# A change to a kernel

A Trainium2 kernel in raw Bass. Each change is traced through the code before it is run; then its result is given, and at the end why.

## The inputs

From the reference program:

~~~python
kernel_name = 'mk_adj_seq_d4_adj_r2_72b908'
~~~

The reference program's inputs, by name, type and shape:

~~~text
x: float32 [32, 256, 256]
adj: int32 [32, 256, 256]
L0_gnn_ln1_g: float32 [256]
L0_gnn_ln1_b: float32 [256]
L0_gnn_ln2_g: float32 [256]
L0_gnn_ln2_b: float32 [256]
L0_gnn_wq: float32 [256, 256]
L0_gnn_bq: float32 [256]
L0_gnn_wk: float32 [256, 256]
L0_gnn_bk: float32 [256]
L0_gnn_wv: float32 [256, 256]
L0_gnn_bv: float32 [256]
L0_gnn_wo: float32 [256, 256]
L0_gnn_bo: float32 [256]
L0_gnn_w1: float32 [256, 1024]
L0_gnn_b1: float32 [1024]
L0_gnn_w2: float32 [1024, 256]
L0_gnn_b2: float32 [256]
L1_gnn_Wq: float32 [256, 256]
L1_gnn_bq: float32 [256]
L1_gnn_Wk: float32 [256, 256]
L1_gnn_bk: float32 [256]
L1_gnn_Wv: float32 [256, 256]
L1_gnn_bv: float32 [256]
L1_gnn_Wo: float32 [256, 256]
L1_gnn_bo: float32 [256]
L1_gnn_gamma: float32 [256]
L1_gnn_beta: float32 [256]
L2_gnn_Wq: float32 [256, 256]
L2_gnn_Wk: float32 [256, 256]
L2_gnn_Wv: float32 [256, 256]
L2_gnn_Wo: float32 [256, 256]
L2_gnn_bo: float32 [256]
L2_gnn_gamma: float32 [256]
L2_gnn_beta: float32 [256]
L3_gnn_Wd: float32 [256, 1024]
L3_gnn_bd: float32 [256]
L3_gnn_Wri: float32 [256, 256]
L3_gnn_bri: float32 [256]
L3_gnn_Wrh: float32 [256, 256]
L3_gnn_brh: float32 [256]
L3_gnn_Wzi: float32 [256, 256]
L3_gnn_bzi: float32 [256]
L3_gnn_Wzh: float32 [256, 256]
L3_gnn_bzh: float32 [256]
L3_gnn_Wni: float32 [256, 256]
L3_gnn_bni: float32 [256]
L3_gnn_Wnh: float32 [256, 256]
L3_gnn_bnh: float32 [256]
L3_gnn_gamma: float32 [256]
L3_gnn_beta: float32 [256]
~~~

## The kernel

This version passes the check below. Parts that the changes do not touch are left out, as marked.

~~~python
from contextlib import ExitStack
import numpy as np
import concourse.bass as bass
from concourse import mybir
F32 = mybir.dt.float32
F32R = mybir.dt.float32r
I32 = mybir.dt.int32
ALU = mybir.AluOpType
ACT = mybir.ActivationFunctionType
P = 128
D = 256
DC = D // P
RT = D // P
W = RT * D
H = 8
HD = D // H
HPC = P // HD
# ... lines 18 to 23 stand in the diff
AGG_EPS = 1e-8
GROUPS = [["q0", "k0", "v0", "o0"], ["w1"], ["w2"], ["q1", "k1", "v1", "o1"],
          ["wd"], ["ri", "rh", "zi", "zh"], ["ni", "nh"], ["q2T", "k2T", "v2T", "o2"]]
WIDE = {"w1": 8, "w2": 8, "wd": 8}
NBLOCK = 0
WAT = {}
# ... lines 30 to 33 left out
WAT["qk2"], WAT["vo2"] = NBLOCK, NBLOCK + DC
# ... lines 35 to 43 left out
def attention(s, a):
    steps = []
    for t in range(H + 2):
        if t < H:
            steps.append(("score", s, a, t))
        if 1 <= t <= H:
            steps.append(("turn_p", s, a, t - 1))
        if t >= 2:
# ... lines 52 to 78 stand in the diff
        if step != "*":
            out.append(step)
# ... lines 81 to 97 stand in the diff
        for step in BODY:
            self.rate[step[0]] = self.rate.get(step[0], 0) + 1
            self.rate[step[:2]] = self.rate.get(step[:2], 0) + 1
    def enter(self, step):
        for key in (step[0], step[:2]):
            self.here[key] = self.here.get(key, 0) + 1
# ... lines 104 to 110 left out
    def value(self, key, per, less):
        n = per * (self.base.get(key, 0) + self.here.get(key, 0)) - less
        if self.i is None or not self.rate.get(key):
            return n
        return self.i * (per * self.rate[key]) + n
def build(nc, x, adj, weights, cols, rows, out):
# ... lines 117 to 120 left out
    with ExitStack() as ctx:
        def sb(name, shape, dt=F32):
            return ctx.enter_context(nc.sbuf_tensor(name, shape, dt))
        def sem(name):
            return ctx.enter_context(nc.semaphore(name))
        WH = sb("WH", [P, NBLOCK, D], F32R)
        WL = sb("WL", [P, NBLOCK, D], F32R)
        colv = sb("colv", [P, NCOL])
# ... lines 129 to 135 stand in the diff
        ones_r = sb("ones_r", [P, P], F32R)
        vb = sb("vb", [P, DC, P])
        xin = sb("xin", [P, 2, RT, D])
        adjb = sb("adjb", [P, 2, RT, D], I32)
        nb = sb("nb", [P, 2, 2, W])
        res = sb("res", [P, 2, RT, D])
        y = sb("y", [P, 2, RT, D])
        nx = sb("nx", [P, 2, RT, D])
        qh = sb("qh", [P, 2, DC, D], F32R)
        ql = sb("ql", [P, 2, DC, D], F32R)
        kh = sb("kh", [P, 2, DC, D], F32R)
# ... lines 147 to 158 stand in the diff
        nmax2 = sb("nmax2", [P, RT])
        rsum2 = sb("rsum2", [P, RT])
        rec2 = sb("rec2", [P, RT])
        S = sb("S", [P, 2, RT, D])
        PT = sb("PT", [P, 2, DC, D])
        nmax = sb("nmax", [P, 2, RT])
        rsum = sb("rsum", [P, RT, H])
        rec = sb("rec", [P, RT, H])
        bank = ctx.enter_context(nc.psum_tensor("bank", [P, 8, W], F32))
        def halved(b):
            return bank[:, b, :].rearrange("p (c n) -> p c n", c=2)
        def flat(ap):
            return ap.rearrange("p a b -> p (a b)")
        def f32(ap):
            return ap.bitcast(F32)
        stage = nb[:, :, :, :].rearrange("p a b c -> p (a b c)")
        nbias = [[nb[:, s, a, :].rearrange("p (r k) -> p r k", r=RT) for a in range(2)] for s in range(2)]
# ... lines 176 to 181 stand in the diff
            n = FF // D if name == "w1" else 1
            a = WAT[name] + c * n
            return half[:, a:a + n, :].rearrange("p b d -> p (b d)")[:, lo:hi]
        def col(name, c=0):
            return colv[:, CAT[name] + c:CAT[name] + c + 1]
        def bcol(name, c=0):
# ... lines 188 to 190 left out
        s_ident0, s_ident, s_const = sem("s_ident0"), sem("s_ident"), sem("s_const")
# ... lines 192 to 197 left out
        stored = [sem("stored0"), sem("stored1")]
        prepped = sem("prepped")
        stat_ok = sem("stat_ok")
        mean_ok = sem("mean_ok")
        var_ok = sem("var_ok")
        rstd_ok = sem("rstd_ok")
        cent_ok = sem("cent_ok")
        norm_ok = sem("norm_ok")
        res_ok = sem("res_ok")
        turn_mm = sem("turn_mm")
        turn_hi, turn_lo = sem("turn_hi"), sem("turn_lo")
        qk_mm = sem("qk_mm")
        qk_hi, qk_lo = sem("qk_hi"), sem("qk_lo")
        v_mm, v_ok = sem("v_mm"), sem("v_ok")
# ... lines 212 to 222 left out
        a2_mm, a2_hi, a2_lo = sem("a2_mm"), sem("a2_hi"), sem("a2_lo")
        score2_mm = sem("score2_mm")
        score2_max, prob2_ok = sem("score2_max"), sem("prob2_ok")
        turn_p2_mm, turn_p2_ok = sem("turn_p2_mm"), sem("turn_p2_ok")
        z2_mm, rec2_ok, z2_ok = sem("z2_mm"), sem("rec2_ok"), sem("z2_ok")
# ... lines 228 to 234 stand in the diff
        relu_hi, relu_lo = sem("relu_hi"), sem("relu_lo")
        hid_mm, out_mm = sem("hid_mm"), sem("out_mm")
        gate_act = sem("gate_act")
        pre_ok = sem("pre_ok")
        cand_ok = sem("cand_ok")
        mix_ok = sem("mix_ok")
# ... lines 241 to 255 left out
            def wait(s, key, per=1, less=0, alone=False):
                ins = e.wait_ge(s, tally.value(key, per, less))
                if alone:
                    ins.then_inc(waited, 1)
            return wait
        def group_span(j):
            return WAT[GROUPS[j][0]], sum(WIDE.get(n, DC) for n in GROUPS[j])
        @block.sync
        def _(e):
# ... lines 265 to 268 left out
            at = 0
            for j, names in enumerate(GROUPS):
                n = sum(WIDE.get(m, DC) for m in names) * D
                if j >= 1:
                    e.wait_ge(s_wlo, j)
                e.dma_start(stage[:, 0:n], weights[:, at:at + n]).then_inc(s_staged, 16)
                at += n
            def load(s, ahead):
                g = s if t.i is None else t.i * 2 + (2 * ahead + s)
                if ahead:
                    wait(turn_hi, "turn", alone=True)
                    wait(res_ok, "residual", alone=True)
                    wait(adjT_mm, "turn_adj", alone=True)
                e.dma_start(xin[:, s, :, :], x_v[bass.ds(g, 1), :, :, :].rearrange("a p r d -> (a p) r d")).then_inc(x_in[s], 16)
                e.dma_start(adjb[:, s, :, :], adj_v[bass.ds(g, 1), :, :, :].rearrange("a p r d -> (a p) r d")).then_inc(adj_in[s], 16)
            def store(s):
                g = 2 * loops + s if t.i is None else t.i * 2 + s
                wait(norm_ok, "norm", 2, alone=True)
                e.dma_start(out_v[bass.ds(g, 1), :, :, :].rearrange("a p r d -> (a p) r d"), y[:, s, :, :]).then_inc(stored[s], 16)
            walk(e, t, {"load": load, "store": store})
            for s in range(2):
                wait(stored[s], ("store", s), 16)
        @block.gpsimd
        def _(e):
# ... lines 293 to 309 stand in the diff
                src, name = {"in": (xin, "bo0"), "mid": (y, "b2"), "x2": (y, "bo1"), "l1": (nx, "bo2")}[which]
                if which == "in":
                    wait(x_in[s], ("load", s), 16)
                    if t.i is not None:
                        wait(mix_ok, "gates", 4)
                elif which == "mid":
                    wait(proj_ok, "proj")
                elif which == "x2":
                    wait(sum_ok, "mlp_sum")
                else:
                    wait(norm_ok, "norm", 2)
                for r in range(RT):
                    op = e.tensor_tensor(res[:, s, r, :], src[:, s, r, :], row(name), ALU.add)
                op.then_inc(res_ok, 1)
            def high(slot, done):
                e.tensor_scalar(hh[:, slot, :], hf[:, slot, :], 1.0, 0.0, ALU.mult, ALU.add).then_inc(done, 1)
            def low(slot, done):
                e.tensor_tensor(hl[:, slot, :], hf[:, slot, :], f32(hh[:, slot, :]), ALU.subtract).then_inc(done, 1)
# ... lines 328 to 334 left out
            def hidden(s):
                wait(norm_ok, "norm", 2, alone=True)
                e.tensor_scalar(flat(hidh[s]), flat(nx[:, s, :, :]), 1.0, 0.0, ALU.mult, ALU.add).then_inc(hid_hi, 1)
            def agg(s, d):
                if d >= 2:
                    wait(wd_mm, "wd")
                wait(agg_ok, "agg", alone=True)
                high(d % 2, agg_hi)
                wait(agg_hi, "agg")
                low(d % 2, agg_lo)
            def relu(s):
                wait(relu_ok, "relu", 2, alone=True)
                high(0, relu_hi)
            walk(e, t, {"stats": stats, "residual": residual, "up": up, "hidden": hidden, "agg": agg,
                        "relu": relu})
        @block.scalar
        def _(e):
            t = Tally(loops)
            wait = waiter(e, t)
            for j in range(len(GROUPS) - 1):
# ... lines 355 to 358 left out
                e.activation(flat(WH[:, a:a + n, :]), stage[:, 0:n * D], ACT.Copy).then_inc(s_whi, 1)
            for j, name in enumerate(("qk2", "vo2")):
                e.wait_ge(s_prod, j + 1)
                e.activation(flat(WH[:, WAT[name]:WAT[name] + DC, :]), bank[:, 4 + j, :], ACT.Copy).then_inc(s_whi, 1)
            def copy(dst, src, done):
# ... lines 364 to 370 stand in the diff
                    for m in range(DC):
                        bc = bcol("q%d" % a, m) if n == 0 else (bcol("k0", m) if a == 0 else col("bk1", m))
                        e.activation(dst[:, s, m, :], halved(b)[:, m, :], ACT.Identity, bias=bc).then_inc(qk_hi, 1)
            def v(s, a):
                wait(v_mm, "v")
                copy(flat(V[:, s, :, :]), bank[:, 7, :], v_ok)
# ... lines 377 to 381 left out
            def turn_p(s, a, h):
# ... lines 383 to 385 left out
                copy(flat(PT[:, h % 2, :, :]), bank[:, 2, :], turn_p_ok)
            def up(s, j):
# ... lines 388 to 390 left out
                for f in range(2):
                    e.activation(hf[:, j % 2, f * D:f * D + D], halved(6 + j % 2)[:, f, :], ACT.Gelu,
                                 bias=bcol("b1", 2 * j + f)).then_inc(up_act, 1)
            def a2(s):
                wait(a2_mm, "a2")
                copy(flat(qh[:, s, :, :]), bank[:, 5, :], a2_hi)
            def score2(s):
                for r in range(RT):
                    wait(score2_max, "score2", 2, 1 - r)
                    e.activation(hf[:, 0, r * D:r * D + D], hf[:, 0, r * D:r * D + D], ACT.Exp, bias=nmax2[:, r:r + 1],
                                 scale=-1.0, accum_out=rsum2[:, r:r + 1]).then_inc(prob2_ok, 1)
            def turn_p2(s):
                wait(turn_p2_mm, "turn_p2")
                copy(hf[:, 1, :], bank[:, 7, :], turn_p2_ok)
# ... lines 405 to 417 stand in the diff
                for m in range(DC):
                    e.activation(res[:, s, m, :], halved(7)[:, m, :], ACT.Identity, bias=bcol("nh", m)).then_inc(gate_act, 1)
                wait(pre_ok, "gates", 2)
# ... lines 421 to 427 stand in the diff
            t = Tally(loops)
# ... lines 429 to 435 stand in the diff
            tsc(bias[:, BAT["r"]:BAT["r"] + 2 * DC], halves[:, :], 0.5, None, ALU.mult).then_inc(s_bias, 1)
            tsc(bias[:, BAT["nh"]:BAT["nh"] + DC], colv[:, CAT["bnh"]:CAT["bnh"] + DC], 0.5, None, ALU.mult).then_inc(s_bias, 1)
            tsc(bias[:, BAT["q1"]:BAT["q1"] + DC], colv[:, CAT["bq1"]:CAT["bq1"] + DC], -QSCALE, None, ALU.mult).then_inc(s_bias, 1)
            tsc(ones_r[:, :], ones[:, :], 1.0, None, ALU.mult).then_inc(s_bias, 1)
            def spread(src, n):
                for c in range(DC):
                    tsc(vb[:, c, :], ones[:, :], src(c), None, ALU.mult).then_inc(s_vb, 1)
            def scale(lo, n, by, const):
                part = stage[:, lo:lo + n]
                if by is None:
                    return tsc(part, part, const, None, ALU.mult)
                return tsc(part, part, by, const, ALU.mult, ALU.mult)
            def split_low(j, a, n, src):
                e.wait_ge(s_whi, j + 1)
                tt(flat(WL[:, a:a + n, :]), src, f32(flat(WH[:, a:a + n, :])), ALU.subtract).then_inc(s_wlo, 1)
            for j in range(len(GROUPS)):
                e.wait_ge(s_staged, 16 * (j + 1))
                if j == 0:
                    e.wait_ge(s_fold, 1)
                    for n, name in enumerate(("q0", "k0", "v0")):
                        tt(bias[:, BAT[name]:BAT[name] + DC], bank[:, 4, DC * n:DC * n + DC],
                           colv[:, CAT["b" + name]:CAT["b" + name] + DC], ALU.add).then_inc(s_bias, 1)
                    e.wait_ge(s_bias, 9)
                    tsc(bias[:, BAT["q0"]:BAT["q0"] + DC], bias[:, BAT["q0"]:BAT["q0"] + DC], -QSCALE, None, ALU.mult).then_inc(s_bias, 1)
                    spread(lambda c: bcol("v0", c), 0)
                    e.wait_ge(s_fold, 2)
                    tt(row("bo0"), bank[:, 5, 0:D], row("bo0"), ALU.add).then_inc(s_rowfix, 1)
# ... lines 463 to 466 left out
                elif j == 1:
                    e.wait_ge(s_fold, 3)
                    tt(bias[:, BAT["b1"]:BAT["b1"] + FF // P], bank[:, 6, 0:FF // P],
                       colv[:, CAT["b1"]:CAT["b1"] + FF // P], ALU.add).then_inc(s_bias, 1)
# ... lines 471 to 473 left out
                elif j == 3:
                    spread(lambda c: col("bv1", c), 1)
                    e.wait_ge(s_fold, 4)
                    tt(row("bo1"), bank[:, 7, 0:D], row("bo1"), ALU.add).then_inc(s_rowfix, 1)
                    scale(0, DC * D, None, -QSCALE).then_inc(s_scaled, 1)
                elif j == 6:
                    scale(DC * D, DC * D, None, 0.5).then_inc(s_scaled, 1)
                elif j == 7:
                    scale(0, DC * D, None, -1.0 / float(np.sqrt(D))).then_inc(s_scaled, 1)
                if j < len(GROUPS) - 1:
                    a, n = group_span(j)
                    split_low(j, a, n, stage[:, 0:n * D])
            for n, name in enumerate(("qk2", "vo2")):
                split_low(len(GROUPS) - 1 + n, WAT[name], DC, bank[:, 4 + n, :])
# ... lines 488 to 493 stand in the diff
                wait(prepped, "prep", 7, 6)
                stt(n0, f, -0.1, f, ALU.mult, ALU.mult).then_inc(prepped, 1)
                tsc(n1, f, 0.0, BIG, ALU.is_le, ALU.mult).then_inc(prepped, 1)
                wait(prepped, "prep", 7, 4)
                tt(n0, n0, n1, ALU.add).then_inc(prepped, 1)
                wait(prepped, "prep", 7, 3)
                tsc(n1, f, 0.0, BIG, ALU.is_equal, ALU.mult).then_inc(prepped, 1)
                wait(prepped, "prep", 7, 2)
                e.tensor_reduce(keep[:, s, :], nbias[s][1], mybir.AxisListType.X, ALU.min).then_inc(prepped, 1)
                wait(prepped, "prep", 7, 1)
                tsc(keep[:, s, :], keep[:, s, :], 1.0, None, ALU.is_lt).then_inc(prepped, 1)
            def stats(s, which):
                src = source(s, which)
                if which == "in":
                    wait(x_in[s], ("load", s), 16)
                elif which == "fin":
                    wait(back_mm, "turn_back")
                else:
                    wait(proj_ok, "proj")
                for r in range(RT):
                    e.bn_stats(st[:, r, :], src[:, r, :]).then_inc(stat_ok, 1)
# ... lines 515 to 520 stand in the diff
            def centre(s, which):
                src, dst = source(s, which), (y if which == "fin" else nx)
                for r in range(RT):
                    wait(mean_ok, "stats", 2, 1 - r)
# ... lines 525 to 532 stand in the diff
                            ALU.subtract, ALU.mult).then_inc(norm_ok, 1)
                    else:
                        dst = (y if which == "fin" else nx)[:, s, r, :]
                        wait(cent_ok, "centre", 2, 1 - r)
# ... lines 537 to 543 stand in the diff
                    for m in range(DC):
                        bc = bcol("q%d" % a, m) if n == 0 else (bcol("k0", m) if a == 0 else col("bk1", m))
                        stt(lo[:, s, m, :], halved(b)[:, m, :], bc, f32(hi[:, s, m, :]), ALU.add, ALU.subtract).then_inc(qk_lo, 1)
            def score(s, a, h):
                if h >= 2:
                    wait(turn_p_mm, "turn_p")
                wait(score_mm, "score", alone=True)
                for r in range(RT):
                    e.tensor_tensor_reduce(S[:, h % 2, r, :], halved(h % 2)[:, r, :], nbias[s][a][:, r, :], 1.0, 3.3e38,
                                           ALU.add, ALU.min, nmax[:, h % 2, r:r + 1]).then_inc(score_max, 1)
            def heads(s, a):
                wait(pv_mm, "pv")
                e.reciprocal(flat(rec[:, :, :]), flat(rsum[:, :, :])).then_inc(rec_ok, 1)
                wait(rec_ok, "heads")
                tt(flat(nx[:, s, :, :]).rearrange("p (n e) -> p n e", e=HD),
                   bank[:, 3, :].rearrange("p (n e) -> p n e", e=HD),
                   flat(rec[:, :, :]).unsqueeze(2).to_broadcast([P, RT * H, HD]), ALU.mult).then_inc(heads_ok, 1)
            def proj(s, name):
                wait(proj_mm, "proj")
                wait(res_ok, "residual")
                tt(flat(y[:, s, :, :]), bank[:, 5, :], flat(res[:, s, :, :]), ALU.add).then_inc(proj_ok, 1)
            def mlp_sum(s):
                wait(down_mm, "down")
                wait(res_ok, "residual")
                tt(flat(y[:, s, :, :]), bank[:, 5, :], flat(res[:, s, :, :]), ALU.add).then_inc(sum_ok, 1)
            def a2(s):
                wait(a2_hi, "a2")
                tt(flat(ql[:, s, :, :]), bank[:, 5, :], f32(flat(qh[:, s, :, :])), ALU.subtract).then_inc(a2_lo, 1)
            def score2(s):
                wait(score2_mm, "score2", alone=True)
                for r in range(RT):
                    e.tensor_tensor_reduce(hf[:, 0, r * D:r * D + D], halved(6)[:, r, :], nbias[s][1][:, r, :],
                                           keep[:, s, r:r + 1], 3.3e38, ALU.add, ALU.min, nmax2[:, r:r + 1]).then_inc(score2_max, 1)
            def z2(s):
                wait(z2_mm, "z2")
                e.reciprocal(rec2[:, :], rsum2[:, :]).then_inc(rec2_ok, 1)
                wait(rec2_ok, "z2")
                for r in range(RT):
                    tsc(y[:, s, r, :], halved(5)[:, r, :], rec2[:, r:r + 1], None, ALU.mult).then_inc(z2_ok, 1)
            def hidden(s):
                wait(hid_hi, "hidden")
                tt(flat(hidl[s]), flat(nx[:, s, :, :]), f32(flat(hidh[s])), ALU.subtract).then_inc(hid_lo, 1)
            def masks(s, p):
                wait(adjT_ok, "turn_adj")
                if p:
                    wait(agg_mm, "agg")
                for l in range(2):
# ... lines 591 to 602 stand in the diff
                   rc[:, d % 2, :].unsqueeze(1).to_broadcast([P, DC, D]), ALU.mult).then_inc(agg_ok, 1)
            def relu(s):
# ... lines 605 to 619 stand in the diff
                stt(flat(y[:, s, :, :]), r, 0.5, n, ALU.mult, ALU.add).then_inc(mix_ok, 1)
            walk(e, t, {"prep": prep, "stats": stats, "centre": centre, "norm": norm, "turn": turn, "qk": qk,
                        "score": score, "heads": heads, "proj": proj, "mlp_sum": mlp_sum, "a2": a2, "score2": score2,
                        "z2": z2, "hidden": hidden, "masks": masks, "count": count, "agg": agg, "relu": relu,
                        "gates": gates})
        @block.tensor
        def _(e):
            t = Tally(loops)
            wait = waiter(e, t)
            def mm3(dst, left, right, first=True, last=True, shared=False):
                (lh, ll), (rh, rl) = left, right
                e.matmul(dst, lh, rh, start=first, stop=False, skip_group_check=shared)
                e.matmul(dst, lh, rl, start=False, stop=False, skip_group_check=shared)
# ... lines 633 to 649 stand in the diff
                return stage[:, a:a + n]
            e.wait_ge(s_vecs, 32)
            e.wait_ge(s_staged, 16)
            for n in range(3):
                for m in range(DC):
                    for c in range(DC):
                        ins = e.matmul(bank[:, 4, DC * n + m:DC * n + m + 1], staged(DC * n, c, m * P, P), col("ln1_b", c),
# ... lines 657 to 659 left out
            for c in range(DC):
                ins = e.matmul(bank[:, 5, 0:D], vb[:, c, :], staged(3 * DC, c, 0, D), start=c == 0, stop=c == DC - 1)
            ins.then_inc(s_fold, 1)
            e.wait_ge(s_staged, 32)
            for f in range(FF // P):
                for c in range(DC):
                    ins = e.matmul(bank[:, 6, f:f + 1], staged(0, c, f * P, P, FF), col("ln2_b", c),
# ... lines 667 to 670 left out
            for c in range(DC):
                ins = e.matmul(bank[:, 7, 0:D], vb[:, c, :], staged(3 * DC, c, 0, D), start=c == 0, stop=c == DC - 1)
# ... lines 673 to 675 left out
            for n in range(2):
                for m in range(DC):
                    for c in range(DC):
                        ins = e.matmul(halved(4 + n)[:, m, :], staged(2 * DC * n, c, m * P, P), staged(2 * DC * n + DC, c, 0, D),
                                       start=c == 0, stop=c == DC - 1)
                ins.then_inc(s_prod, 1)
            e.wait_ge(s_wlo, len(GROUPS) + 1)
            e.wait_ge(s_ident, 1)
            def turn(s, src):
# ... lines 685 to 691 stand in the diff
                else:
                    wait(z2_ok, "z2", 2)
                for c in range(DC):
                    for r in range(RT):
                        ins = e.transpose(halved(4)[:, c, r * P:r * P + P], rows[:, s, r, c * P:c * P + P], ident[:, :])
# ... lines 697 to 708 stand in the diff
                    wait(qk_lo, "qk", 4)
                if h >= 2:
                    wait(score_max, "score", 2, 4)
                for r in range(RT):
                    ins = mm3(halved(h % 2)[:, r, :],
                              (qh[p:p + HD, s, c, r * P:r * P + P], ql[p:p + HD, s, c, r * P:r * P + P]),
                              (kh[p:p + HD, s, c, :], kl[p:p + HD, s, c, :]))
                ins.then_inc(score_mm, 1)
            def turn_p(s, a, h):
# ... lines 718 to 720 left out
                for k in range(DC):
                    for r in range(RT):
                        ins = e.transpose(halved(2)[:, k, r * P:r * P + P], S[:, h % 2, r, k * P:k * P + P], ident[:, :])
                ins.then_inc(turn_p_mm, 1)
            def pv(s, a, h):
# ... lines 726 to 728 left out
                for r in range(RT):
                    for k in range(DC):
                        ins = e.matmul(halved(3)[:, r, h * HD:h * HD + HD], PT[:, h % 2, k, r * P:r * P + P],
                                       V[:, s, k, h * HD:h * HD + HD], start=k == 0, stop=k == DC - 1)
                ins.then_inc(pv_mm, 1)
            def proj(s, name):
                wait(turn_lo, "turn")
                by_row(5, name).then_inc(proj_mm, 1)
            def up(s, j):
                wait(turn_lo, "turn")
                if j >= 2:
                    wait(up_act, "up", 2, 4)
                for f in range(2):
                    for c in range(DC):
                        ins = mm3(halved(6 + j % 2)[:, f, :], w2("w1", c, (2 * j + f) * P, P), tT(c), c == 0, c == DC - 1)
                ins.then_inc(up_mm, 1)
            def down(s, j):
                wait(up_lo, "up", 1, min(j + 2, UPS - 1) - j)
                for f in range(2):
                    for r in range(RT):
                        at = f * D + r * P
                        ins = mm3(halved(5)[:, r, :], (hh[:, j % 2, at:at + P], hl[:, j % 2, at:at + P]),
                                  w2("w2", 2 * j + f, 0, D), (j, f, r) == (0, 0, 0), (j, f) == (UPS - 1, 1), True)
                ins.then_inc(down_mm, 1)
            def a2(s):
                wait(turn_lo, "turn")
                for m in range(DC):
                    ins = by_feature(5, "qk2", m)
                ins.then_inc(a2_mm, 1)
            def score2(s):
                wait(a2_lo, "a2")
                for r in range(RT):
                    for c in range(DC):
                        ins = mm3(halved(6)[:, r, :], (qh[:, s, c, r * P:r * P + P], ql[:, s, c, r * P:r * P + P]), tT(c),
                                  c == 0, c == DC - 1)
                ins.then_inc(score2_mm, 1)
            def turn_p2(s):
                wait(prob2_ok, "score2", 2)
                for k in range(DC):
                    for r in range(RT):
                        ins = e.transpose(halved(7)[:, k, r * P:r * P + P], hf[:, 0, r * D + k * P:r * D + k * P + P], ident[:, :])
                ins.then_inc(turn_p2_mm, 1)
            def z2(s):
                wait(turn_p2_ok, "turn_p2")
                for r in range(RT):
                    for k in range(DC):
                        ins = e.matmul(halved(5)[:, r, :], hf[:, 1, k * D + r * P:k * D + r * P + P], nx[:, s, k, :],
                                       start=k == 0, stop=k == DC - 1)
                ins.then_inc(z2_mm, 1)
            def turn_adj(s):
                for k in range(DC):
                    for r in range(RT):
                        ins = e.transpose(halved(7)[:, k, r * P:r * P + P], adjf[s][:, r, k * P:k * P + P], ident[:, :])
                ins.then_inc(adjT_mm, 1)
# ... lines 783 to 791 stand in the diff
                    wait(agg_ok, "agg", 1, 2)
                for c in range(DC):
                    for k in range(DC):
                        for n, half in enumerate((hidh[s], hidl[s])):
                            ins = e.matmul(halved(6 + d % 2)[:, c, :], half[:, k, c * P:c * P + P], mask[s][d % 2][:, k, :],
                                           start=(k, n) == (0, 0), stop=(k, n) == (DC - 1, 1))
                ins.then_inc(agg_mm, 1)
            def wd(s, d):
                wait(agg_lo, "agg", 1, 0 if d == LABELS - 1 else 1)
                for c in range(DC):
                    for m in range(DC):
                        ins = mm3(halved(4)[:, m, :], w2("wd", DC * d + c, m * P, P),
# ... lines 804 to 806 left out
            def gates_hid(s):
                for b, name in ((5, "rh"), (6, "zh")):
                    for m in range(DC):
                        by_feature(b, name, m, first=m == 0, last=False, shared=True)
                for m in range(DC):
                    by_feature(7, "nh", m)
            def gates_out(s):
                wait(relu_lo, "relu")
                for b, name, fresh in ((5, "ri", False), (6, "zi", False), (4, "ni", True)):
                    for m in range(DC):
                        for c in range(DC):
                            ins = mm3(halved(b)[:, m, :], w2(name, c, m * P, P),
                                      (hh[:, 0, c * D:c * D + D], hl[:, 0, c * D:c * D + D]),
                                      fresh and c == 0, c == DC - 1, not fresh)
                ins.then_inc(out_mm, 1)
            def turn_back(s):
                wait(mix_ok, "gates", 4)
                for r in range(RT):
                    for c in range(DC):
                        ins = e.transpose(halved(5)[:, r, c * P:c * P + P], y[:, s, c, r * P:r * P + P], ident[:, :])
# ... lines 827 to 833 stand in the diff
    import concourse.bacc as _bacc
    from concourse import mybir as _mybir
    from concourse.bass_utils import run_bass_kernel_spmd as _run
    a = {k: _np.asarray(v) for k, v in inputs.items()}
    def chunks(w):
        return w.reshape(w.shape[0] // P, P, w.shape[1]).transpose(1, 0, 2).reshape(P, -1)
    mats = {"q0": a["L0_gnn_wq"], "k0": a["L0_gnn_wk"], "v0": a["L0_gnn_wv"], "o0": a["L0_gnn_wo"],
            "w1": a["L0_gnn_w1"], "w2": a["L0_gnn_w2"],
            "q1": a["L1_gnn_Wq"], "k1": a["L1_gnn_Wk"], "v1": a["L1_gnn_Wv"], "o1": a["L1_gnn_Wo"],
            "wd": a["L3_gnn_Wd"].T, "ri": a["L3_gnn_Wri"].T, "rh": a["L3_gnn_Wrh"].T, "zi": a["L3_gnn_Wzi"].T,
# ... lines 844 to 861 left out
    args = [nc.dram_tensor(n, v.shape, _mybir.dt.from_np(v.dtype), kind="ExternalInput").ap() for n, v in arrays.items()]
    args.append(nc.dram_tensor("out", a["x"].shape, _mybir.dt.float32, kind="ExternalOutput").ap())
# ... lines 864 to 866 left out
~~~

## The check

Each version is built for the chip and then run in the instruction-level simulator with its race detector on. The run must end, and the outputs must be finite and agree with the reference within bounds. A version can fail by a data race, a semaphore race, a deadlock, NaN or inf, wrong values, a read of memory that it has not written, or a refusal by the build. The simulator fills memory that was never written with NaN and refuses most reads of bytes that still belong to an earlier tile.

## Change 1, to the kernel above

~~~diff
--- before.py
+++ after.py
@@ -18,6 +18,7 @@
 FF = 4 * D
 UPS = FF // P // 2
 LABELS = 4
+CW = 2
 BIG = 1e38
 QSCALE = float(1.0 / np.sqrt(HD))
 LN_EPS = 1e-5
@@ -52,27 +53,47 @@
             steps.append(("pv", s, a, t - 2))
     return steps + [("heads", s, a)]
 def before(s):
-    return [("prep", s), ("stats", s, "in"), "*", "*", ("norm", s, "in"), ("residual", s, "in"), "*",
-            ("turn", s, "norm"), "*", ("qk", s, 0), ("v", s, 0)]
+    return [("stats", s, "in"), "*", "*", ("norm", s, "in"), ("prep", s), ("residual", s, "in"), "*",
+            ("turn", s, "in"), "*", "*", ("qk", s, 0), ("v", s, 0)]
 def middle(s):
-    out = ["*", "*", ("turn", s, "heads"), "*", "*", ("proj", s, "o0"), ("residual", s, "mid"),
-           ("stats", s, "mid"), "*", "*", "*", "*", ("norm", s, "mid"), "*", ("turn", s, "norm"), "*", "*"]
+    out = ["*"] * 6 + [("turn", s, "heads")] + ["*"] * 3 + [("proj", s, "o0"), ("residual", s, "mid"), ("stats", s, "mid")]
+    out += ["*"] * 8 + [("norm", s, "mid"), ("turn", s, "norm")] + ["*"] * 3
     for j in range(UPS + 2):
         if j < UPS:
             out.append(("up", s, j))
         if j >= 2:
             out.append(("down", s, j - 2))
-        out.append("*")
-    return out + [("mlp_sum", s), "*", "*", ("turn", s, "sum"), ("residual", s, "x2"), "*", "*", ("qk", s, 1), ("v", s, 1)]
-def late(s):
-    return [("turn", s, "heads"), "*", "*", ("proj", s, "o1"), ("stats", s, "l1"), ("centre", s, "l1"),
-            ("turn_adj", s), "*", "*", "*", ("norm", s, "l1"), ("residual", s, "l1"), "*",
-            ("turn", s, "norm"), "*", "*", ("a2", s), "*", "*", ("score2", s), "*", "*", ("turn_p2", s), "*", "*",
-            ("z2", s), "*", ("turn", s, "z2"), "*", "*", ("proj", s, "vo2"),
-            ("stats", s, "l2"), ("centre", s, "l2"), "*", ("masks", s, 0), ("count", s, 0), "*",
-            ("norm", s, "l2"), ("hidden", s), ("turn", s, "norm"), "*", "*",
-            ("agg", s, 0), ("agg", s, 1), ("masks", s, 1), ("wd", s, 0), ("count", s, 1), ("agg", s, 2),
-            ("wd", s, 1), ("agg", s, 3), ("wd", s, 2), ("wd", s, 3), ("relu", s), ("gates_hid", s), "*", ("gates_out", s), ("gates", s)]
+    return out + [("mlp_sum", s)] + ["*"] * 3 + [("turn", s, "sum"), ("residual", s, "x2")] + ["*"] * 3 + [
+        ("qk", s, 1), ("v", s, 1)]
+def late(s, nxt):
+    out = ["*"] * 3 + [("turn", s, "heads")] + ["*"] * 2 + [("proj", s, "o1"), ("stats", s, "l1"), ("centre", s, "l1"),
+           ("turn_adj", s)]
+    out += ["*"] * 4 + [("norm", s, "l1"), ("residual", s, "l1"), ("turn", s, "norm")] + ["*"] * 2
+    out += [("a2", s)] + ["*"] * 2 + [("score2", s)] + ["*"] * 3 + [("turn_p2", s)] + ["*"] + [("z2", s), "*",
+           ("turn", s, "z2"), "*", "*", ("proj", s, "vo2"), ("stats", s, "l2"), ("centre", s, "l2")]
+    out += [("masks", s, 0), ("count", s, 0)] + ["*"] * 4
+    out += [("norm", s, "l2"), ("hidden", s), ("turn", s, "norm"), ("spread", s, 0)]
+    if nxt:
+        out += [("load", s, 1)]
+    out += ["*"] * 3 + [("agg", s, 0), ("agg", s, 1)]
+    if nxt:
+        out += [("stats", s, "in")]
+    out += [("masks", s, 1), ("count", s, 1), ("wd", s, 0), ("spread", s, 1), ("agg", s, 2)]
+    if nxt:
+        out += [("norm", s, "in")]
+    out += [("wd", s, 1), ("agg", s, 3), ("wd", s, 2), ("wd", s, 3), ("relu", s), ("gates_hid", s)]
+    if nxt:
+        out += [("turn", s, "in")]
+    out += [("gates_out", s), ("gates", s)]
+    if nxt:
+        out += [("qk", s, 0), ("v", s, 0)]
+    out += [("turn_back", s)]
+    if nxt:
+        out += [("residual", s, "in")]
+    out += [("stats", s, "fin"), ("centre", s, "fin"), ("norm", s, "fin"), ("store", s)]
+    if nxt:
+        out += [("prep", s)]
+    return out
 def slot(att, lin):
     att, out = list(att), []
     for step in lin:
@@ -81,17 +102,11 @@
         elif att:
             out.append(att.pop(0))
     return out + att
-def tail(s):
-    return [("turn_back", s), ("stats", s, "fin"), ("centre", s, "fin"), ("norm", s, "fin"), ("store", s)]
-def finish(s, nxt):
-    if nxt:
-        return late(s) + [("load", s, 1)] + ["*"] + tail(s) + before(s)
-    return late(s) + tail(s)
 PROLOGUE = [("load", 0, 0), ("load", 1, 0)] + slot([], before(0)) + slot(attention(0, 0), before(1))
 BODY = (slot(attention(1, 0), middle(0)) + slot(attention(0, 1), middle(1))
-        + slot(attention(1, 1), finish(0, True)) + slot(attention(0, 0), finish(1, True)))
+        + slot(attention(1, 1), late(0, True)) + slot(attention(0, 0), late(1, True)))
 EPILOGUE = (slot(attention(1, 0), middle(0)) + slot(attention(0, 1), middle(1))
-            + slot(attention(1, 1), finish(0, False)) + slot([], finish(1, False)))
+            + slot(attention(1, 1), late(0, False)) + slot([], late(1, False)))
 class Tally:
     def __init__(self, loops):
         self.loops, self.i, self.base, self.rate, self.here = loops, None, {}, {}, {}
@@ -129,7 +144,6 @@
         rowv = sb("rowv", [P, len(ROWV), D])
         bias = sb("bias", [P, 14 + FF // P])
         halves = sb("halves", [P, 2 * DC])
-        lneps = sb("lneps", [P, RT])
         power = sb("power", [P, RT])
         ident = sb("ident", [P, P])
         ones = sb("ones", [P, P])
@@ -147,12 +161,13 @@
         kl = sb("kl", [P, 2, DC, D], F32R)
         V = sb("V", [P, 2, RT, D])
         keep = sb("keep", [P, 2, RT])
-        tTh = sb("tTh", [P, DC, D], F32R)
-        tTl = sb("tTl", [P, DC, D], F32R)
+        tTh = sb("tTh", [P, 2, DC, D], F32R)
+        tTl = sb("tTl", [P, 2, DC, D], F32R)
         hf = sb("hf", [P, 2, W])
         hh = sb("hh", [P, 2, W], F32R)
         hl = sb("hl", [P, 2, W], F32R)
         rc = sb("rc", [P, 2, D])
+        rcnt = sb("rcnt", [P, 2 * RT])
         st = sb("st", [P, RT, 6])
         mv = sb("mv", [P, RT, 2])
         rstd = sb("rstd", [P, 2, RT])
@@ -176,6 +191,7 @@
         adjf = [f32(adjb[:, s, :, :]) for s in range(2)]
         adjT = [nbias[s][0] for s in range(2)]
         mask = [[qh[:, s, :, :], ql[:, s, :, :]] for s in range(2)]
+        rspread = [res[:, s, :, :].rearrange("p r (n m) -> p (r n) m", m=P) for s in range(2)]
         hidh = [kh[:, s, :, :] for s in range(2)]
         hidl = [kl[:, s, :, :] for s in range(2)]
         def wt(half, name, c, lo, hi):
@@ -228,7 +244,8 @@
         hid_hi, hid_lo = sem("hid_hi"), sem("hid_lo")
         adjT_mm, adjT_ok = sem("adjT_mm"), sem("adjT_ok")
         mask_ok = sem("mask_ok")
-        cnt_mm, cnt_eps, rc_ok = sem("cnt_mm"), sem("cnt_eps"), sem("rc_ok")
+        cnt_mm, cnt_eps, rc_ok, rcol_ok = sem("cnt_mm"), sem("cnt_eps"), sem("rc_ok"), sem("rcol_ok")
+        spread_mm, spread_ok = sem("spread_mm"), sem("spread_ok")
         agg_mm, agg_ok, agg_hi, agg_lo = sem("agg_mm"), sem("agg_ok"), sem("agg_hi"), sem("agg_lo")
         wd_mm = sem("wd_mm")
         relu_ok = sem("relu_ok")
@@ -293,17 +310,14 @@
             t = Tally(loops)
             wait = waiter(e, t)
             e.memset(ident[:, :], 0.0).then_inc(s_ident0, 1)
-            e.memset(lneps[:, :], LN_EPS).then_inc(s_const, 1)
             e.memset(power[:, :], -0.5).then_inc(s_const, 1)
             e.memset(ones[:, :], 1.0).then_inc(s_const, 1)
             e.wait_ge(s_ident0, 1)
             e.affine_select(out=ident[:, :], in_=ident[:, :], compare_op=ALU.not_equal, fill=1.0,
                             base=0, pattern=[[-1, P]], channel_multiplier=1).then_inc(s_ident, 1)
-            e.wait_ge(s_const, 3)
+            e.wait_ge(s_const, 2)
             e.wait_ge(s_rowfix, 2)
             def stats(s, which):
-                wait(mean_ok, "stats", 2)
-                e.tensor_tensor(rstd[:, s, :], mv[:, :, 1], lneps[:, :], ALU.add).then_inc(var_ok, 1)
                 wait(var_ok, "stats")
                 e.tensor_tensor(rstd[:, s, :], rstd[:, s, :], power[:, :], ALU.pow).then_inc(rstd_ok, 1)
             def residual(s, which):
@@ -364,7 +378,7 @@
                 e.activation(dst, src, ACT.Copy).then_inc(done, 1)
             def turn(s, src):
                 wait(turn_mm, "turn")
-                copy(flat(tTh[:, :, :]), bank[:, 4, :], turn_hi)
+                copy(flat(tTh[:, int(src == "in"), :, :]), bank[:, 4, :], turn_hi)
             def qk(s, a):
                 for n, (dst, b) in enumerate(((qh, 5), (kh, 6))):
                     wait(qk_mm, "qk", 2, 1 - n)
@@ -405,13 +419,18 @@
             def turn_adj(s):
                 wait(adjT_mm, "turn_adj")
                 copy(flat(adjT[s]), bank[:, 7, :], adjT_ok)
+            def spread(s, p):
+                if p:
+                    wait(agg_ok, "agg")
+                wait(spread_mm, "spread")
+                copy(flat(rc[:, :, :]), bank[:, 5, :], spread_ok)
             def relu(s):
                 wait(wd_mm, "wd")
                 for m in range(DC):
                     e.activation(hf[:, 0, m * D:m * D + D], halved(4)[:, m, :], ACT.Relu, bias=col("bd", m)).then_inc(relu_ok, 1)
             def gates(s):
                 wait(out_mm, "gates_out")
-                for b, name, dst in ((5, "r", hf[:, 1, :]), (6, "z", flat(V[:, s, :, :]))):
+                for b, name, dst in ((5, "r", hf[:, 1, :]), (6, "z", hf[:, 0, :])):
                     for m in range(DC):
                         e.activation(dst[:, m * D:m * D + D], halved(b)[:, m, :], ACT.Tanh, bias=bcol(name, m),
                                      scale=0.5).then_inc(gate_act, 1)
@@ -421,7 +440,7 @@
                 for m in range(DC):
                     e.activation(res[:, s, m, :], hf[:, 1, m * D:m * D + D], ACT.Tanh, bias=col("bni", m)).then_inc(cand_ok, 1)
             walk(e, t, {"turn": turn, "qk": qk, "v": v, "score": score, "turn_p": turn_p, "up": up, "a2": a2,
-                        "score2": score2, "turn_p2": turn_p2, "turn_adj": turn_adj, "relu": relu,
+                        "score2": score2, "turn_p2": turn_p2, "turn_adj": turn_adj, "spread": spread, "relu": relu,
                         "gates": gates})
         @block.vector
         def _(e):
@@ -429,7 +448,7 @@
             wait = waiter(e, t)
             tsc, tt, stt = e.tensor_scalar, e.tensor_tensor, e.scalar_tensor_tensor
             e.wait_ge(s_vecs, 32)
-            e.wait_ge(s_const, 3)
+            e.wait_ge(s_const, 2)
             tt(halves[:, 0:DC], colv[:, CAT["bri"]:CAT["bri"] + DC], colv[:, CAT["brh"]:CAT["brh"] + DC], ALU.add).then_inc(s_bias, 1)
             tt(halves[:, DC:2 * DC], colv[:, CAT["bzi"]:CAT["bzi"] + DC], colv[:, CAT["bzh"]:CAT["bzh"] + DC], ALU.add).then_inc(s_bias, 1)
             e.wait_ge(s_bias, 2)
@@ -488,6 +507,8 @@
             def source(s, which):
                 return halved(5) if which == "fin" else (xin if which == "in" else y)[:, s, :, :]
             def prep(s):
+                if t.i is not None:
+                    wait(stored[s], ("store", s), 16)
                 f, n0, n1 = flat(adjf[s]), nb[:, s, 0, :], nb[:, s, 1, :]
                 wait(adj_in[s], ("load", s), 16)
                 e.tensor_copy(f, flat(adjb[:, s, :, :])).then_inc(prepped, 1)
@@ -515,6 +536,8 @@
                 for r in range(RT):
                     wait(stat_ok, "stats", 2, 1 - r, alone=True)
                     e.bn_aggr(mv[:, r, :], st[:, r, :]).then_inc(mean_ok, 1)
+                wait(mean_ok, "stats", 2)
+                tsc(rstd[:, s, :], mv[:, :, 1], LN_EPS, None, ALU.add).then_inc(var_ok, 1)
             def gains(which):
                 n = {"l1": "1", "l2": "2", "fin": "3"}[which]
                 return row("g" + n), row("be" + n)
@@ -525,8 +548,6 @@
                     stt(dst[:, s, r, :], src[:, r, :], mv[:, r, 0:1], gains(which)[0], ALU.subtract, ALU.mult).then_inc(cent_ok, 1)
             def norm(s, which):
                 wait(rstd_ok, "stats")
-                if which == "in" and t.i is not None:
-                    wait(stored[s], ("store", s), 16)
                 for r in range(RT):
                     if which in ("in", "mid"):
                         tsc(nx[:, s, r, :], source(s, which)[:, r, :], mv[:, r, 0:1], rstd[:, s, r:r + 1],
@@ -537,7 +558,8 @@
                         stt(dst, dst, rstd[:, s, r:r + 1], gains(which)[1], ALU.mult, ALU.add).then_inc(norm_ok, 1)
             def turn(s, src):
                 wait(turn_hi, "turn")
-                tt(flat(tTl[:, :, :]), bank[:, 4, :], f32(flat(tTh[:, :, :])), ALU.subtract).then_inc(turn_lo, 1)
+                w = int(src == "in")
+                tt(flat(tTl[:, w, :, :]), bank[:, 4, :], f32(flat(tTh[:, w, :, :])), ALU.subtract).then_inc(turn_lo, 1)
             def qk(s, a):
                 for n, (hi, lo, b) in enumerate(((qh, ql, 5), (kh, kl, 6))):
                     wait(qk_hi, "qk", 4, 2 - 2 * n)
@@ -591,12 +613,16 @@
                     tsc(flat(mask[s][l]), flat(adjT[s]), float(2 * p + l + 1), None, ALU.is_equal).then_inc(mask_ok, 1)
             def count(s, p):
                 wait(cnt_mm, "count")
-                tsc(flat(rc[:, :, :]), bank[:, 5, :], AGG_EPS, None, ALU.add).then_inc(cnt_eps, 1)
+                tsc(rcnt[:, :], bank[:, 5, 0:4 * CW:CW], AGG_EPS, None, ALU.add).then_inc(cnt_eps, 1)
                 wait(cnt_eps, "count")
-                e.reciprocal(flat(rc[:, :, :]), flat(rc[:, :, :])).then_inc(rc_ok, 1)
+                e.reciprocal(rcnt[:, :], rcnt[:, :]).then_inc(rc_ok, 1)
+                wait(rc_ok, "count")
+                for n in range(2 * RT):
+                    ins = tsc(rspread[s][:, n, :], ones[:, :], rcnt[:, n:n + 1], None, ALU.mult)
+                ins.then_inc(rcol_ok, 1)
             def agg(s, d):
                 wait(agg_mm, "agg")
-                wait(rc_ok, "count")
+                wait(spread_ok, "spread")
                 if d >= 2:
                     wait(agg_lo, "agg", 1, 2)
                 tt(hf[:, d % 2, :].rearrange("p (c m) -> p c m", c=DC), halved(6 + d % 2),
@@ -605,15 +631,15 @@
                 wait(relu_hi, "relu")
                 tt(hl[:, 0, :], hf[:, 0, :], f32(hh[:, 0, :]), ALU.subtract).then_inc(relu_lo, 1)
             def gates(s):
-                r, z, n = hf[:, 1, :], flat(V[:, s, :, :]), flat(res[:, s, :, :])
+                r, z, n = hf[:, 1, :], hf[:, 0, :], flat(res[:, s, :, :])
                 wait(gate_act, "gates", 6)
                 stt(r, r, 1.0, n, ALU.add, ALU.mult).then_inc(pre_ok, 1)
                 wait(pre_ok, "gates", 2, 1)
                 tt(r, bank[:, 4, :], r, ALU.add).then_inc(pre_ok, 1)
                 wait(cand_ok, "gates", 2)
-                tt(r, f32(flat(tTh[:, :, :])), n, ALU.subtract).then_inc(mix_ok, 1)
+                tt(r, f32(flat(tTh[:, 0, :, :])), n, ALU.subtract).then_inc(mix_ok, 1)
                 wait(mix_ok, "gates", 4, 3)
-                tt(r, r, f32(flat(tTl[:, :, :])), ALU.add).then_inc(mix_ok, 1)
+                tt(r, r, f32(flat(tTl[:, 0, :, :])), ALU.add).then_inc(mix_ok, 1)
                 wait(mix_ok, "gates", 4, 2)
                 stt(r, z, 1.0, r, ALU.add, ALU.mult).then_inc(mix_ok, 1)
                 wait(mix_ok, "gates", 4, 1)
@@ -633,17 +659,17 @@
                 return e.matmul(dst, ll, rh, start=False, stop=last, skip_group_check=shared)
             def w2(name, c, lo, n):
                 return wt(WH, name, c, lo, lo + n), wt(WL, name, c, lo, lo + n)
-            def tT(c, lo=0, n=D):
-                return tTh[:, c, lo:lo + n], tTl[:, c, lo:lo + n]
-            def by_feature(b, name, m, done=None, first=True, last=True, shared=False):
+            def tT(c, lo=0, n=D, new=0):
+                return tTh[:, new, c, lo:lo + n], tTl[:, new, c, lo:lo + n]
+            def by_feature(b, name, m, first=True, last=True, shared=False, new=0):
                 for c in range(DC):
-                    ins = mm3(halved(b)[:, m, :], w2(name, c, m * P, P), tT(c), first and c == 0,
+                    ins = mm3(halved(b)[:, m, :], w2(name, c, m * P, P), tT(c, new=new), first and c == 0,
                               last and c == DC - 1, shared)
                 return ins
-            def by_row(b, name):
+            def by_row(b, name, new=0):
                 for r in range(RT):
                     for c in range(DC):
-                        ins = mm3(halved(b)[:, r, :], tT(c, r * P, P), w2(name, c, 0, D), c == 0, c == DC - 1)
+                        ins = mm3(halved(b)[:, r, :], tT(c, r * P, P, new), w2(name, c, 0, D), c == 0, c == DC - 1)
                 return ins
             def staged(block, c, lo, n, width=D):
                 a = block * D + c * width + lo
@@ -685,7 +711,7 @@
                 rows = y if src in ("sum", "z2") else nx
                 if src == "heads":
                     wait(heads_ok, "heads")
-                elif src == "norm":
+                elif src in ("norm", "in"):
                     wait(norm_ok, "norm", 2)
                 elif src == "sum":
                     wait(sum_ok, "mlp_sum")
@@ -697,12 +723,14 @@
                 ins.then_inc(turn_mm, 1)
             def qk(s, a):
                 wait(turn_lo, "turn")
+                if a == 0 and t.i is not None:
+                    wait(gate_act, "gates", 6)
                 for b, name in ((5, "q%d" % a), (6, "k%d" % a)):
                     for m in range(DC):
-                        ins = by_feature(b, name, m)
+                        ins = by_feature(b, name, m, new=int(a == 0))
                     ins.then_inc(qk_mm, 1)
             def v(s, a):
-                by_row(7, "v%d" % a).then_inc(v_mm, 1)
+                by_row(7, "v%d" % a, int(a == 0)).then_inc(v_mm, 1)
             def score(s, a, h):
                 c, p = h // HPC, h % HPC * HD
                 if h == 0:
@@ -783,9 +811,17 @@
             def count(s, p):
                 wait(mask_ok, "masks", 2)
                 for l in range(2):
-                    for k in range(DC):
-                        ins = e.matmul(halved(5)[:, l, :], ones_r[:, :], mask[s][l][:, k, :], start=k == 0, stop=k == DC - 1)
+                    for r in range(RT):
+                        at = (l * RT + r) * CW
+                        for k in range(DC):
+                            ins = e.matmul(bank[:, 5, at:at + CW], mask[s][l][:, k, r * P:r * P + P], ones_r[:, 0:CW],
+                                           start=k == 0, stop=k == DC - 1)
                 ins.then_inc(cnt_mm, 1)
+            def spread(s, p):
+                wait(rcol_ok, "count")
+                for n in range(2 * RT):
+                    ins = e.transpose(bank[:, 5, n * P:n * P + P], rspread[s][:, n, :], ident[:, :])
+                ins.then_inc(spread_mm, 1)
             def agg(s, d):
                 wait(hid_lo, "hidden")
                 if d >= 2:
@@ -827,7 +863,7 @@
                 ins.then_inc(back_mm, 1)
             walk(e, t, {"turn": turn, "qk": qk, "v": v, "score": score, "turn_p": turn_p, "pv": pv, "proj": proj,
                         "up": up, "down": down, "a2": a2, "score2": score2, "turn_p2": turn_p2, "z2": z2,
-                        "turn_adj": turn_adj, "count": count, "agg": agg, "wd": wd, "gates_hid": gates_hid,
+                        "turn_adj": turn_adj, "count": count, "spread": spread, "agg": agg, "wd": wd, "gates_hid": gates_hid,
                         "gates_out": gates_out, "turn_back": turn_back})
 def kernel(**inputs):
     import numpy as _np
~~~

### Trace

1. Hunks in order.
- `CW = 2`: a constant for the count width.
- Schedule: `before`, `middle` and `late(s, nxt)` are rewritten. `late` now places `stats in`, `norm in`, `turn in`, `qk 0` and `v 0` of the next graph among `agg`, `gates` and `turn_back`. `tail` and `finish` go.
- Buffers: `lneps` dropped, `tTh`/`tTl` get two slots, `rcnt` is new, and `rspread` is a view of `res`.
- Semaphores: `rcol_ok`, `spread_mm` and `spread_ok` are new.
- GpSimd: the `lneps` memset goes, `s_const` falls from 3 to 2, and `var_ok` moves to Vector.
- Scalar: `turn` writes slot `int(src == "in")`; a new `spread` copies bank 5 to `rc`; z goes to `hf[:, 0, :]`.
- Vector: `prep` waits on `stored`, `stats` adds epsilon, `norm` loses its stored wait, `turn` uses slots, and `count` works on `rcnt` and writes `rspread`. `agg` waits on `spread_ok`, and `gates` reads z from `hf`.
- Tensor: `tT`, `by_feature` and `by_row` take `new`. `turn` accepts "in", `qk` waits on `gate_act`, `count` writes eight columns of bank 5, and `spread` transposes into bank 5.

2. Constants. Two memsets remain on `s_const` (`power`, `ones`), and both waits now ask for 2. `ones_r` is still written by Vector from `ones`. These close.

3. Slot counts. One attention has 8 score, 8 turn_p, 8 pv and 1 heads, 25 steps. `late` has stars 3+2+4+2+2+3+1+1+2+4+3 = 27, so attention ends before `agg 0`. `middle` has 6+3+8+3+6 = 26. No attention step trails behind the new steps.

4. Count and spread on bank 5. Count writes columns 0 to 7, and Vector reads 0, 2, 4, 6 with `bank[:, 5, 0:4 * CW:CW]`, four values into `rcnt` [P, 4]. Each `start` clears bits over the bank, but every earlier group is already closed, so data stays. Spread 0 waits for `rcol_ok` 1 before it transposes into bank 5. Does count 1 overwrite bank 5 while Scalar still copies it? Count 1 waits `mask_ok`; Vector's `masks 1` follows its `agg 0` and `agg 1`, which waited `spread_ok`. That chain holds.

5. `rc` is overwritten by spread 1. Scalar waits `agg_ok` at 2, after both Vector reads. `rspread` shares bytes with `res`: the last reader of the old `res` is Vector's `proj vo2`, whose `proj_ok` Vector itself waits for in `stats l2`, and Scalar's later gate write waits `out_mm`. Residual "in" waits `mix_ok` 4 per gates. All of these are ordered.

6. Early `norm in` writes `nx[:, s]`. The readers on other engines are the transposes of `turn norm`, covered by Vector's `turn_hi` wait, and GpSimd `hidden`, covered by `hid_hi`. `mv` is shared, but no other stats step falls between `stats in` and `norm in`. `rstd` goes through `var_ok` and `rstd_ok`. The moved store wait in `prep` follows `store` in the list, and Sync needs only the `norm fin` results, so no cycle appears.

7. Bank 4 around `relu`. For body trip 0, s=0, Tensor issues `wd 3` (bank 4), `gates_hid` (banks 5, 6, 7), `turn in` (bank 4), `gates_out` (banks 5, 6, then 4). Scalar reads bank 4 in `relu`: `wait(wd_mm, "wd")` then `e.activation(hf[:, 0, ...], halved(4)[:, m, :], ACT.Relu, ...)`. What makes `turn in` wait for that read? Its only wait is `elif src in ("norm", "in"): wait(norm_ok, "norm", 2)`. `norm in` sits before `wd 1` in the list, so that value is met without relu. `gates_hid` has no wait at all. Its last earlier wait, `agg_lo` in `wd 3`, predates the relu read. Hence the transposes into `halved(4)` are unordered against Scalar's relu reads of the same bank. The 36 matmuls of `gates_hid` give time, not an order.

8. Does the other side of `turn in` close? Scalar copies bank 4 into `tTh[:, 1]`, and Vector subtracts from bank 4 into `tTl[:, 1]`. Both happen after `relu` on their queues. `gates_out` then starts `ni` fresh in bank 4, with only `wait(relu_lo, "relu")`. `relu_lo` comes from Vector's `relu`, which precedes Vector's `turn` step, so it says nothing about the turn reads. Tensor waits `turn_lo` only later, in `qk`. The `ni` writes therefore have no order against either reader of the transposed x.

9. Bank 5 at the end. Tensor runs `qk 0` (banks 5 and 6), `v 0` (bank 7), `turn_back` (bank 5). `turn_back` waits `mix_ok` for gates, 4 increments. Vector issues them in `gates`, before its own `qk` step, whose `stt(lo[...], halved(b)...)` reads bank 5; Scalar reads it too with `qk_hi`. Nothing on Tensor waits `qk_lo` there, as `score` of the next attention comes later. This is a third unordered overwrite.

10. The other side of `qk 0` is sound: `wait(gate_act, "gates", 6)` covers Scalar's reads of banks 5, 6 and 7. Banks 6 and 7 for `gates_hid` are covered by `agg_lo`. z in `hf[:, 0]` follows `out_mm`, which follows `relu_lo`, so the old relu data is consumed.

11. Could omitted lines supply the order? The complete Tensor bodies of `turn` (apart from nothing between its waits and transposes), `gates_hid` and `gates_out` are printed. The omitted lines around `wd` hold the end of its matmul call. The body of `walk` is not shown, but the printed waits are per step. The PSUM page of the Trainium skill says that Tensor against Scalar or Vector on one bank and quadrant must be guarded by a semaphore, and that the hardware does not arbitrate.

12. Weighing. No build refusal or waiting cycle was found. The three missing orderings hold on every schedule: relu read against `turn in`, turn reads against `ni`, and qk reads against `turn_back`. The first is met earliest, in the first body trip. Wrong values are possible if timing overlaps, but a detector that follows semaphores should report the race first. The forecast is a data race on PSUM bank 4.

Verdict before the run: it fails with a data race (chance of passing: 6 in 100).

### Result

The version failed with a data race.

~~~text
PsumBankConflict: PSUM bank conflict (core 0): PE WRITE(bank) and the earlier Activation READ(bank) both use PSUM bank 4, partitions 0-31, and nothing orders them: the earlier instruction is Activation instruction #162 and engine PE is only synchronized with Activation instructions through #160.
Prior Instruction I-1046 : ACT Activation out=[dt.float32@hf_set+256:[[1024, 128], [1, 256]]] in=[dt.float32@bank_set+2304:[[4096, 128], [1, 256]], dt.float32@colv_set+21:[[42, 128], [1, 1]], 1, 0] func=ActivationFunctionType.Relu  update:S[relu_ok]++1
Current Instruction I-4402 :  PE Matmult wait:S[norm_ok]>=R[PE_tmp_4399] out=[dt.float32@bank_set+2048:[[4096, 128], [1, 128]]] in=[dt.float32@ident_set:[[128, 128], [1, 128]], dt.float32@nx_set:[[1024, 128], [1, 128]]] start_tensor_calc=True stop_tensor_calc=True is_transpose=True tile_size=(128, 128) tile_position=(0, 0) 
~~~

## Trying a fix

Step 7 found it: #162 is the Activation Relu read at `bank_set+2304`, PE covers only #160, and the PE transpose carries `norm_ok` alone. It needs `relu_ok`. Steps 8 and 9 hold too, so `ni` gets `turn_lo` and `turn_back` gets `qk_lo`.

~~~diff
--- before.py
+++ after.py
@@ -713,4 +713,6 @@
                     wait(heads_ok, "heads")
                 elif src in ("norm", "in"):
+                    if src == "in" and t.i is not None:
+                        wait(relu_ok, "relu", 2)
                     wait(norm_ok, "norm", 2)
                 elif src == "sum":
@@ -848,4 +850,5 @@
                     by_feature(7, "nh", m)
             def gates_out(s):
+                wait(turn_lo, "turn")
                 wait(relu_lo, "relu")
                 for b, name, fresh in ((5, "ri", False), (6, "zi", False), (4, "ni", True)):
@@ -857,4 +860,5 @@
                 ins.then_inc(out_mm, 1)
             def turn_back(s):
+                wait(qk_lo, "qk", 4)
                 wait(mix_ok, "gates", 4)
                 for r in range(RT):
~~~

`relu_ok` rises twice per relu. Vector raises `turn_lo` and `qk_lo` only after waiting for Scalar's reads, so each covers both readers. All the steps waited for stand earlier in the list on every engine, so no cycle appears, and in the epilogue the values are already met. The prologue skips the relu wait. The risk is a further fault behind the first, since later steps were never reached; the other bank, `res`, `rc` and `hf` handovers appear closed. Chance of passing: 84 in 100.

The patched version passed the check.

The pass confirms that the three waits together leave no fault that the check reports; no hunk ran alone, and the patched version was not run on a chip. The patch cures the fault and keeps the schedule. It orders slightly more than it must: `wait(turn_lo, "turn")` also holds back `ri` and `zi`, which write banks 5 and 6. Only `ni` writes bank 4, so the wait could stand just before it.

## Why change 1 failed

Accesses of two engines to one PSUM bank and quadrant need an order through semaphores, directly or through a chain; the rule comes from the message and the Trainium skill's PSUM page. Before the change, the next graph's `norm` followed Vector's `gates`, which waited for `gate_act` from Scalar, behind `relu`. The page measures a hardware error and wrong read data for such a pair, so a chip would be exposed too.

The trace in hindsight. Step 7 decided the case, and steps 8 and 9 hold as well: the failing code has no wait for the readers of bank 4 before `ni`, nor for those of bank 5 before `turn_back`. The patched version supplies both waits, though no run shown reports either fault.

The recount of step 3 agrees: 27 stars in `late`, 26 in `middle` and 25 attention steps. Step 11 set aside the unseen body of `walk`; the message confirms that it adds no order for the first pair.

To carry over. When a reordered schedule changes which steps stand between two engines' accesses to one PSUM bank and quadrant, check that some wait on the later step's engine can be met only after the earlier access is complete, directly or through other semaphores, because a wait for the new input data may no longer imply it.
